# A change to a kernel

A Trainium2 kernel in raw Bass. Each change is traced through the code before it is run; then its result is given, and at the end why.

## The inputs

The reference program's inputs, by name, type and shape:

~~~text
x: float32 [16, 256, 512]
ctx_2048: float32 [16, 256, 512]
mask_Bx1x2048_fk1: float32 [16, 1, 512]
L0_attn_w_q: float32 [512, 2048]
L0_attn_w_kv: float32 [512, 1024]
L0_attn_w_dense: float32 [2048, 512]
L0_xattn_Wq: float32 [256, 256]
L0_xattn_bq: float32 [256]
L0_xattn_Wk: float32 [256, 256]
L0_xattn_bk: float32 [256]
L0_xattn_Wv: float32 [256, 256]
L0_xattn_bv: float32 [256]
L0_ffn_Wg: float32 [8, 512]
L0_ffn_W1: float32 [8, 256, 512]
L0_ffn_W2: float32 [8, 512, 256]
L0_ffn_W3: float32 [8, 256, 512]
L0_ffn_bias: float32 [8]
~~~

## The kernel

This version passes the check below. Parts that the changes do not touch are left out, as marked.

~~~python
from contextlib import ExitStack
import concourse.bass as bass
from concourse import mybir
F32 = mybir.dt.float32
F32R = mybir.dt.float32r
BF16 = mybir.dt.bfloat16
I32 = mybir.dt.int32
ACT = mybir.ActivationFunctionType
ALU = mybir.AluOpType
AX = mybir.AxisListType
P = 128
BANK = 512
# ... lines 13 to 18 left out
def attention_phase(nc, x_rows, w_q, w_kv, w_dense, x1_rows, TOKENS, HIDDEN, SEQ, HEADS, GROUPS):
    D = P
    HALVES = 2
    G = GROUPS // HALVES
    HPG = HEADS // GROUPS
    NH = G * HPG
    TB = BANK // P
    KT = HIDDEN // P
# ... lines 27 to 34 left out
    with ExitStack() as ctx:
        def sb(name, shape, dt=F32):
            return ctx.enter_context(nc.sbuf_tensor(name, shape, dt))
        def psum(name, shape):
            return ctx.enter_context(nc.psum_tensor(name, shape, F32))
        def sem(name):
            return ctx.enter_context(nc.semaphore("a_" + name))
# ... lines 42 to 51 left out
        xn = sb("xn", [P, TB, HIDDEN])
        xT = [sb(f"xT_{s}", [P, KT, BANK], F32R) for s in "hl"]
# ... lines 54 to 59 left out
        ident = sb("ident", [P, P])
# ... lines 61 to 72 left out
        ps_c = psum("ps_c", [P, BANK])
        ps_d = psum("ps_d", [P, BANK])
        consts = sem("consts")
# ... lines 76 to 145 left out
        with nc.Block() as block:
# ... lines 147 to 149 left out
                def load_weights(half, which):
                    for n in which:
                        _high, _low, raw, src = chunks(half)[n]
                        sp.dma_start(raw, src).then_inc(w_loaded[n], 16)
# ... lines 154 to 223 left out
                def exponentials(t, u):
                    s = u % 2
                    act.wait_ge(max_done, UNITS * t + u + 1)
                    nc.scalar.activation(probs[:, s, 0:P], ps_s[s][:, 0:P], ACT.Exp, bias=negmax[:, s, 0:1],
                                         accum_out=rowsum[:, s, 0:1])
                    nc.scalar.activation(probs[:, s, P:3 * P], ps_s[s][:, P:3 * P], ACT.Exp,
                                         bias=negmax[:, s, 1:2], accum_out=rowsum[:, s, 1:2]).then_inc(exp_done, 1)
# ... lines 231 to 234 left out
                def weights_high(half, n):
                    high, _low, raw, _src = chunks(half)[n]
                    act.wait_ge(w_loaded[n], 16 * (half + 1))
                    nc.scalar.activation(high, raw, ACT.Copy).then_inc(w_high, 1)
# ... lines 239 to 285 left out
            def _(dve):
                def low(dst, ps, h):
                    return nc.vector.tensor_tensor(dst, ps, h.bitcast(F32), ALU.subtract)
                def row_stats(t, n):
                    if n == 0:
                        dve.wait_ge(x_loaded, 16 * (t + 1))
                    nc.vector.bn_stats(stats[:, n, :], x_in[:, n, :]).then_inc(stats_done, 1)
# ... lines 293 to 346 left out
                def weights_low(half, n):
                    high, low_part, raw, _src = chunks(half)[n]
                    dve.wait_ge(w_high, half * NCH + n + 1)
                    nc.vector.tensor_tensor(low_part, raw, high.bitcast(F32), ALU.subtract).then_inc(w_low, 1)
# ... lines 351 to 478 left out
                def transposes(t, u):
                    s = u % 2
                    pe.wait_ge(probs_done_first, UNITS * t + u + 1)
                    pe.wait_ge(probs_done, UNITS * t + u + 1)
                    for j in range(3):
                        ins = nc.tensor.transpose(ps_pT[s][:, j * P:(j + 1) * P], probs[:, s, j * P:(j + 1) * P], ident[:])
                    ins.then_inc(pT_filled, 1)
# ... lines 486 to 559 left out
def cross_attention_phase(nc, x1_seq, context_seq, mask, mask_cols, w_qT, b_q, w_kT, b_k, w_vT, b_v, aux_dram, rinv_dram, x2_seq):
    B, C, T = x1_seq.shape
# ... lines 562 to 577 left out
    with ExitStack() as ctx:
        def sb(name, shape, dt=F32):
            return ctx.enter_context(nc.sbuf_tensor("b_" + name, shape, dt))
        def psum(name, shape):
            return ctx.enter_context(nc.psum_tensor("b_" + name, shape, F32))
        def sem(name):
            return ctx.enter_context(nc.semaphore("b_" + name))
# ... lines 585 to 590 left out
        bias = {n: sb(f"bias_{n}", [P, 2]) for n in "qk"}
# ... lines 592 to 594 left out
        xn = sb("xn", [P, CT, T])
        xs = [sb(f"x_{s}", [P, CT, T], F32R) for s in "hl"]
        cs = [sb(f"c_{s}", [P, CT, T], F32R) for s in "hl"]
        raw = {n: sb(f"raw_{n}", [P, 2, T]) for n in "qk"}
# ... lines 599 to 610 left out
        ident = sb("ident", [P, P])
# ... lines 612 to 625 left out
        consts = sem("consts")
# ... lines 627 to 675 left out
        TILES = ["k0", "k1", "q0", "q1"]
# ... lines 677 to 699 left out
        def tile_no(b, name):
# ... lines 701 to 709 left out
        SCORES = {"prologue": [("M", q, k, p) for q in (2, 3) for k in range(TBL) for p in range(2)],
# ... lines 711 to 719 left out
        SLOTS = {k: slots(k) for k in SCORES}
# ... lines 721 to 723 left out
        def user_before(where, before, fill):
            i = SCORES[where].index(fill)
            mine = SLOTS[where][i]
# ... lines 727 to 748 left out
        with nc.Block() as block:
# ... lines 750 to 900 left out
            def _(pool):
# ... lines 902 to 939 left out
                def rows(seq, b, j):
# ... lines 941 to 1007 left out
            def _(act):
# ... lines 1009 to 1022 left out
                def normalised(b):
# ... lines 1024 to 1026 left out
                    for k in range(CT):
                        nc.scalar.activation(xn[:, k, :], x_in[:, k, :], ACT.Identity, bias=shift[:, k:k + 1],
                                             scale=rstd[:, k:k + 1]).then_inc(xn_done, 1)
# ... lines 1030 to 1090 left out
            def _(dve):
                dve.wait_ge(w_loaded, 16 * 20)
                for n, name in enumerate("qk"):
                    dve.wait_ge(w_high, n + 1)
                    for k in range(CT):
                        for p in range(2):
                            cols = (slice(None), k, slice(p * P, (p + 1) * P))
                            ins = nc.vector.tensor_tensor(
# ... lines 1099 to 1159 left out
                def split_maxima(g):
                    highs, lows = (nm_split[:, :, :, s, :].rearrange("t k i p -> t k p i") for s in range(2))
# ... lines 1162 to 1165 left out
                def reciprocal(g):
                    dve.wait_ge(sums_loaded, 16 * (g + 1))
                    nc.vector.reciprocal(rsum[:], sums[:]).then_inc(r_step, 1)
                    dve.wait_ge(r_step, g + 1)
# ... lines 1170 to 1209 left out
            def _(pe):
# ... lines 1211 to 1264 left out
                def max_scores(where, before, b, q, k, p):
# ... lines 1266 to 1269 left out
                    for i in range(2):
                        rows = slice(SIDE * i, SIDE * i + MAXROWS)
# ... lines 1272 to 1274 left out
                def exp_scores(where, before, b, q, k, p):
# ... lines 1276 to 1278 left out
                    for i in range(2):
                        rows = slice(SIDE * i, SIDE * i + EXPROWS)
# ... lines 1281 to 1335 left out
def in_steps(eng, steps, step, first=2, last=2):
# ... lines 1337 to 1350 left out
def experts_scratch(nc):
    E, T, H = 8, 4096, 512
    return [nc.dram_tensor("rows_by_expert", [E * (T + P) + P, H + 4], F32, kind="Internal").ap()]
def experts_phase(nc, out, w_gT, w_13T, w_2T, bias, rows):
    GT, H = BANK, out.shape[1]
    GROUPS = (out.shape[0] - P) // GT
    x2_rows = out[0:GROUPS * GT].rearrange("(g n) h -> g n h", n=GT)
    T = GROUPS * GT
    E = w_gT.shape[1]
    FF = w_2T.shape[1]
    TB = GT // P
    KT = H // P
    FT = FF // P
    assert GT == BANK and 2 * FF == BANK and H == BANK and E == GROUPS
    REGION = T + P
    PAD_ROW = E * REGION
    W0, W1, BEST, TOKEN, ROW = H, H + 1, H + 2, H + 3, H + 4
    TILES = 2 * T // P + E - 1
    PASSES = ((0, 0), (0, 1), (1, 0))
    with ExitStack() as ctx:
        def sb(name, shape, dt=F32):
            return ctx.enter_context(nc.sbuf_tensor("c_" + name, shape, dt))
        def early(tensors, place_of):
            with ExitStack() as at_first:
# ... lines 1375 to 1384 stand in the diff
        w2_loaded = ctx.enter_context(nc.semaphore("c_w2_loaded"))
        ident = sb("ident", [P, P])
        tile_expert = sb("tile_expert", [P, TILES])
# ... lines 1388 to 1406 stand in the diff
            return ctx.enter_context(nc.sbuf_tensor("r_" + name, shape, dt))
        def psum(name, shape):
# ... lines 1409 to 1415 stand in the diff
        minus_half = sb("minus_half", [P, TB])
        stats = sb("stats", [P, GROUPS, TB, 6])
        mv = sb("mv", [P, GROUPS, TB, 2])
        rstd = sb("rstd", [P, GROUPS, TB])
        shift = sb("shift", [P, GROUPS, TB])
# ... lines 1421 to 1452 stand in the diff
        n_tiles = sb("n_tiles", [P, E])
        first_tile = sb("first_tile", [P, E + 1])
        more_rows = sb("more_rows", [P, E, STEPS])
        tile_row = sb("tile_row", [P, TILES])
        tile_first = sb("tile_first", [P, TILES])
        tile_used = sb("tile_used", [P, TILES])
        tile_opens = sb("tile_opens", [P, TILES])
# ... lines 1460 to 1467 stand in the diff
        wg_high = sem("wg_high")
        wg_low = sem("wg_low")
        x2_loaded = [sem(f"x2_loaded{i}") for i in range(6)]
        w13_loaded = sem("w13_loaded")
        w13_high = sem("w13_high")
# ... lines 1473 to 1480 left out
        xT_low = sem("xT_low")
        logits_out = sem("logits_out")
        logits_copied = sem("logits_copied")
        logits_done = sem("logits_done")
        ez_done = sem("ez_done")
        route = sem("route")
        chosen_done = sem("chosen_done")
        counted = sem("counted")
        placed = sem("placed")
        scattered = [sem(f"scattered{i}") for i in range(6)]
        pads_placed = sem("pads_placed")
        padded = [sem(f"padded{i}") for i in range(2)]
        pad_tile_out = sem("pad_tile_out")
        spare_cleared = sem("spare_cleared")
        table = sem("table")
# ... lines 1496 to 1504 stand in the diff
            @block.sync
            def _(sp):
                def load(G):
                    sp.dma_start(group_rows(G)[:, :, 0:H], x2_rows[G].rearrange("(n p) h -> p n h", p=P)).then_inc(x2_loaded[SLOTS[G]], 16)
                load(0)
                sp.dma_start(wg_raw[:], w_gT.rearrange("(k p) e -> p k e", p=P)).then_inc(small_loaded, 16)
# ... lines 1511 to 1522 stand in the diff
                for e in range(0, E, 2):
                    r = sp.value_load(pad_row_int[0:1, e:e + 1], min_val=e * REGION, max_val=e * REGION + T)
                    sp.dma_start(rows[bass.ds(r, P), :], pad_rows[:]).then_inc(padded[0], 16)
                sp.wait_ge(pad_tile_out, 16)
                sp.wait_ge(spare_cleared, 16)
                sp.wait_ge(padded[0], 16 * E // 2)
# ... lines 1529 to 1534 stand in the diff
                nc.gpsimd.memset(minus_half[:], -0.5).then_inc(consts, 1)
                nc.gpsimd.memset(ones_bf[:], 1.0).then_inc(consts, 1)
                nc.gpsimd.memset(before_bf[:], 1.0).then_inc(consts, 1)
# ... lines 1538 to 1546 stand in the diff
                    pool.wait_ge(aggr_done, TB * (G + 1))
                    nc.gpsimd.tensor_scalar(rstd[:, G], mv[:, G, :, 1], LN_EPS, None, ALU.add).then_inc(norm_step, 1)
                    pool.wait_ge(norm_step, 3 * G + 1)
                    nc.gpsimd.tensor_tensor(rstd[:, G], rstd[:, G], minus_half[:], ALU.pow).then_inc(norm_step, 1)
                    pool.wait_ge(norm_step, 3 * G + 2)
                    nc.gpsimd.tensor_tensor(shift[:, G], mv[:, G, :, 0], rstd[:, G], ALU.mult).then_inc(norm_step, 1)
# ... lines 1553 to 1564 stand in the diff
                                        pattern=[[1, P]], channel_multiplier=-1).then_inc(consts, 1)
                nc.gpsimd.affine_select(out=lower[:], in_=lower[:], compare_op=ALU.is_gt, fill=0.0, base=0,
# ... lines 1567 to 1591 stand in the diff
                        nc.scalar.activation(group_rows(G)[:, n, 0:H], group_rows(G)[:, n, 0:H], ACT.Identity,
                                             bias=shift[:, G, n:n + 1], scale=rstd[:, G, n:n + 1]).then_inc(xn_done, 1)
                def highs(G):
                    if G >= 2:
                        act.wait_ge(logits_out, G - 1)
# ... lines 1597 to 1626 stand in the diff
                    act.dma_start(rows[bass.ds(r, P), :], pad_rows[:]).then_inc(padded[1], 16)
            @block.vector
            def _(dve):
                steps = [0]
                v = nc.vector
                def then(ins):
                    steps[0] += 1
                    ins.then_inc(route, 1)
                    dve.wait_ge(route, steps[0])
                def row_stats(G):
                    dve.wait_ge(x2_loaded[SLOTS[G]], 16 * uses(G))
                    for n in range(TB):
                        v.bn_stats(stats[:, G, n, :], group_rows(G)[:, n, 0:H]).then_inc(stats_done, 1)
                    dve.wait_ge(stats_done, TB * (G + 1))
                    for n in range(TB):
                        v.bn_aggr(mv[:, G, n, :], stats[:, G, n, :]).then_inc(aggr_done, 1)
                def lows(G):
                    for j in range(KT):
# ... lines 1645 to 1716 stand in the diff
                                     times_128[:, None, :].to_broadcast([P, E, STEPS]), ALU.is_gt))
                v.memset(first_tile[:, 0:1], 0.0)
                then(v.tensor_reduce(n_tiles[:], more_rows[:], AX.X, ALU.add))
                for e in range(E):
                    then(v.tensor_tensor(first_tile[:, e + 1:e + 2], first_tile[:, e:e + 1], n_tiles[:, e:e + 1], ALU.add))
                then(v.tensor_tensor(started[:], tile_no[:, :, None].to_broadcast([P, TILES, E - 1]),
                                     first_tile[:, None, 1:E].to_broadcast([P, TILES, E - 1]), ALU.is_ge))
                then(v.tensor_reduce(tile_expert[:], started[:], AX.X, ALU.add))
# ... lines 1725 to 1729 left out
                then(v.tensor_tensor(tile_opens[:], tile_first[:], tile_used[:], ALU.mult))
                then(v.tensor_scalar(tile_opens[:], tile_opens[:], 0.0, None, ALU.is_equal))
                for i in range(2):
                    then(v.tensor_scalar(sent[:, i, :], halves[:, 1 - i:1 - i + TILES], -16.0, None, ALU.add))
                    then(v.tensor_tensor(sent[:, i, :], sent[:, i, :], tile_opens[:], ALU.mult))
                    then(v.tensor_scalar(sent_before[:, i, :], sent[:, i, :], 16.0, None, ALU.add))
                then(v.tensor_scalar(tile_row[:], tile_expert[:], float(REGION), -float(PAD_ROW), ALU.mult, ALU.add))
# ... lines 1737 to 1747 stand in the diff
                        ins.then_inc(xT_filled, 1)
                def logits(G):
                    pe.wait_ge(xT_low, KT * (G + 1))
                    for j in range(KT):
                        for m, (a, c) in enumerate(PASSES):
                            ins = nc.tensor.matmul(ps_rT[:], wg[a][:, j, :], xT[G % 2][c][:, j, :],
# ... lines 1754 to 1790 stand in the diff
        def sb(name, shape, dt=F32):
            return ctx.enter_context(nc.sbuf_tensor("e_" + name, shape, dt))
        def psum(name, shape):
            return ctx.enter_context(nc.psum_tensor("e_" + name, shape, F32))
        def sem(name):
            return ctx.enter_context(nc.semaphore("e_" + name))
        row = [sb(f"row{i}", [P, ROW]) for i in range(2)]
        xT = [sb(f"xT_{s}", [P, 2, KT, P], F32R) for s in "hl"]
# ... lines 1799 to 1806 left out
        weight = [sb(f"weight{i}", [P, 1]) for i in range(2)]
        place = [sb(f"place{i}", [P, 1]) for i in range(2)]
        place_int = [sb(f"place_int{i}", [P, 1], I32) for i in range(2)]
# ... lines 1810 to 1812 left out
        ps_y = [psum(f"ps_y{i}", [P, H]) for i in range(2)]
# ... lines 1814 to 1817 left out
        h_filled = sem("h_filled")
        gate_done = sem("gate_done")
# ... lines 1820 to 1826 stand in the diff
        y_copied = sem("y_copied")
        y_out = [sem(f"y_out{i}") for i in range(2)]
# ... lines 1829 to 1831 left out
        with nc.Block() as block:
            @block.sync
            def _(sp):
                def tile(u, t, i):
# ... lines 1836 to 1839 left out
                    sp.dma_start(row[i][:], rows[bass.ds(r, P), :]).then_inc(row_loaded[i], 16)
                in_steps(sp, TILES, tile, last=1)
            @block.gpsimd
            def _(pool):
                def add_to_tokens(u, i):
# ... lines 1845 to 1848 left out
                    nc.gpsimd.indirect_dma_start(out, bass.IndirectOffsetOnAxis(place_int[i][:], 0), y[i][:], None,
                                                 compute_op=ALU.add).then_inc(y_out[i], 16)
# ... lines 1851 to 1853 left out
                for n in range(2):
                    nc.gpsimd.dma_start(tag[n][:], ident[:, 0:1]).then_inc(y_out[n], 16)
# ... lines 1856 to 1860 left out
            def _(act):
                def high(u, i):
                    act.wait_ge(x_transposed, u + 1)
                    nc.scalar.activation(xT[0][:, i], ps_x[i][:], ACT.Copy).then_inc(x_high, 1)
                def gT_copy(u):
                    act.wait_ge(g_transposed, u + 1)
                    nc.scalar.activation(gT[:], ps_g[:], ACT.Copy).then_inc(gT_done, 1)
                def tile(u, t, i):
                    if not isinstance(u, int) or u:
                        gT_copy(u - 1)
                    if not isinstance(u, int) or u < TILES - 1:
                        high(u + 1, 1 - i)
                    act.wait_ge(h_filled, u + 1)
# ... lines 1874 to 1885 stand in the diff
            def _(dve):
                S = 3
                def low(u, i):
                    dve.wait_ge(x_high, u + 1)
                    nc.vector.tensor_tensor(xT[1][:, i], ps_x[i][:], xT[0][:, i].bitcast(F32), ALU.subtract).then_inc(x_low, 1)
                def meta(u, t, i):
                    expert = tile_expert[:, u:u + 1] if isinstance(u, int) else tile_expert[:, bass.ds(u, 1)]
                    v = nc.vector
                    dve.wait_ge(row_loaded[i], 16 * (t + 1))
                    v.tensor_tensor(is_best[:], row[i][:, BEST:BEST + 1], expert, ALU.is_equal).then_inc(which, 1)
                    v.tensor_tensor(not_best[:], row[i][:, BEST:BEST + 1], expert, ALU.not_equal).then_inc(which, 1)
                    dve.wait_ge(which, S * u + 2)
                    v.tensor_tensor(best_weight[:], row[i][:, W0:W0 + 1], is_best[:], ALU.mult).then_inc(which, 1)
                    v.tensor_copy(place[i][:], row[i][:, TOKEN:TOKEN + 1])
                    dve.wait_ge(which, S * u + 3)
                    v.scalar_tensor_tensor(weight[i][:], row[i][:, W1:W1 + 1], not_best[:], best_weight[:],
                                           ALU.mult, ALU.add).then_inc(meta_done, 1)
                def y_copy(u, t, i):
                    if not isinstance(u, int) or u >= 2:
                        dve.wait_ge(y_out[i], 16 * t + 16)
                    nc.vector.tensor_copy(place_int[i][:], place[i][:]).then_inc(place_done, 1)
                    dve.wait_ge(y_filled, u + 1)
                    nc.vector.tensor_copy(y[i][:], ps_y[i][:]).then_inc(y_copied, 1)
                def tile(u, t, i):
# ... lines 1910 to 1915 left out
                    nc.vector.scalar_tensor_tensor(g[:], ps_h[i][:, FF:], weight[i][:], gate[:], ALU.mult,
                                                   ALU.mult).then_inc(g_done, 1)
# ... lines 1918 to 1923 left out
                def weights_low(e):
                    dve.wait_ge(w13_high, e - SPLIT_FIRST + 1)
                    nc.vector.tensor_tensor(w13[1][:, e], w13[1][:, e].bitcast(F32), w13[0][:, e].bitcast(F32),
                                            ALU.subtract).then_inc(w13_low, 1)
# ... lines 1928 to 1934 left out
                def transposes(u, t, i):
                    pe.wait_ge(row_loaded[i], 16 * (t + 1))
                    for j in range(KT):
                        ins = nc.tensor.transpose(ps_x[i][:, j, :], row[i][:, j * P:(j + 1) * P], ident[:])
                    ins.then_inc(x_transposed, 1)
# ... lines 1940 to 1990 left out
def decoder_layer(nc, x, context, mask, mask_cols, a_wq, a_wkv, a_wd, x_wq, x_bq, x_wk, x_bk, x_wv, x_bv,
                  f_wg, f_w13, f_w2, f_bias, out):
    B, S, H = x.shape
    GROUPS = 4
# ... lines 1995 to 2004 left out
def kernel(**inputs):
# ... lines 2006 to 2009 left out
    B, S, H = a["x"].shape
    C = a["L0_xattn_Wq"].shape[0]
# ... lines 2012 to 2040 left out
~~~

## The check

Each version is built for the chip and then run in the instruction-level simulator with its race detector on. The run must end, and the outputs must be finite and agree with the reference within bounds. A version can fail by a data race, a semaphore race, a deadlock, NaN or inf, wrong values, a read of memory that it has not written, or a refusal by the build. The simulator fills memory that was never written with NaN and refuses most reads of bytes that still belong to an earlier tile.

## Change 1, to the kernel above

~~~diff
--- before.py
+++ after.py
@@ -1375,10 +1375,10 @@
                 early_ones = [at_first.enter_context(nc.sbuf_tensor("c_" + name, shape, dt)) for name, shape, dt in tensors]
             return *early_ones, sb(*place_of)
         w13_high = sb("w13_h", [P, E, KT, 2 * FF], F32R)
-        SPLIT_FIRST = E // 2
+        RAW_FIRST, SPLIT_FIRST = E // 2, 2
         w13_raw, xn_b, above, equal, logits_T, started, w13_low = early([
-            ("w13_raw", [P, SPLIT_FIRST, KT, 2 * FF], F32), ("xn_b", [P, 2 * TB, ROW], F32), ("above", [P, 2 * TB, E, E], F32),
-            ("equal", [P, 2 * TB, E, E], F32), ("logits_T", [E, GT], F32), ("started", [P, TILES, E - 1], F32)], ("w13_l", [P, E, KT, 2 * FF], F32R))
+            ("w13_raw", [P, RAW_FIRST, KT, 2 * FF], F32), ("xn_b", [P, 2 * TB, ROW], F32), ("above", [P, TB, E, E], F32),
+            ("equal", [P, TB, E, E], F32), ("logits_T", [E, GT], F32), ("started", [P, TILES, E - 1], F32)], ("w13_l", [P, E, KT, 2 * FF], F32R))
         w13 = [w13_high, w13_low]
         *xT_parts, w2 = early([(f"xT{i}_{s}", [P, KT, GT], F32R) for i in range(2) for s in "hl"], ("w2", [P, E, FT, H]))
         xT = [xT_parts[0:2], xT_parts[2:4]]
@@ -1388,19 +1388,16 @@
         tile_expert_int = sb("tile_expert_int", [P, TILES], I32)
         tile_row_int = sb("tile_row_int", [P, TILES], I32)
         sent_before = sb("sent_before", [P, 2, TILES], I32)
-        route_tokens(nc, x2_rows, out, w_gT, w_13T, w_2T, bias, rows, w13, w13_raw, SPLIT_FIRST, xn_b, above, equal, logits_T, started, xT, w2,
+        route_tokens(nc, x2_rows, out, w_gT, w_13T, w_2T, bias, rows, w13, w13_raw, RAW_FIRST, SPLIT_FIRST, xn_b, above, equal, logits_T, started, xT, w2,
                      w2_loaded, ident, tile_expert, tile_expert_int, tile_row_int, sent_before,
                      GROUPS, GT, TB, KT, FT, T, H, E, REGION, PAD_ROW, W0, W1, BEST, TOKEN, ROW, TILES, PASSES)
-        run_experts(nc, rows, out, w_13T, w13, SPLIT_FIRST, w2, w2_loaded, ident, tile_expert, tile_expert_int, tile_row_int, sent_before,
+        run_experts(nc, rows, out, w_13T, w13, RAW_FIRST, SPLIT_FIRST, w2, w2_loaded, ident, tile_expert, tile_expert_int, tile_row_int, sent_before,
                     KT, FT, FF, H, E, W0, W1, BEST, TOKEN, ROW, TILES, PASSES)
-def route_tokens(nc, x2_rows, out, w_gT, w_13T, w_2T, bias, rows, w13, w13_raw, SPLIT_FIRST, xn_b, above, equal, logits_T, started, xT, w2, w2_loaded,
+def route_tokens(nc, x2_rows, out, w_gT, w_13T, w_2T, bias, rows, w13, w13_raw, RAW_FIRST, SPLIT_FIRST, xn_b, above, equal, logits_T, started, xT, w2, w2_loaded,
                  ident, tile_expert, tile_expert_int, tile_row_int, sent_before,
                  GROUPS, GT, TB, KT, FT, T, H, E, REGION, PAD_ROW, W0, W1, BEST, TOKEN, ROW, TILES, PASSES):
-    BATCHES = [(0,), (1, 2), (3, 4), (5, 6), (7,)]
     SLOTS = {0: 5, 1: 0, 2: 1, 3: 2, 4: 3, 5: 4, 6: 5, 7: 0}
-    LAST_OF = {batch[-1]: b for b, batch in enumerate(BATCHES)}
-    BB = 2 * TB
-    STATS_AHEAD, APPLY_AHEAD = 3, 2
+    STATS_AT = {2: 6, 3: 7}
     assert GROUPS == 8
     with ExitStack() as ctx:
         def sb(name, shape, dt=F32):
@@ -1409,7 +1406,7 @@
             return ctx.enter_context(nc.psum_tensor("r_" + name, shape, F32))
         def sem(name):
             return ctx.enter_context(nc.semaphore("r_" + name))
-        xn = [sb("xn_a", [P, BB, ROW]), xn_b, sb("xn_c", [P, BB, ROW])]
+        xn = [sb("xn_a", [P, 2 * TB, ROW]), xn_b, sb("xn_c", [P, 2 * TB, ROW])]
         wg_raw = sb("wg_raw", [P, KT, E])
         wg = [sb(f"wg_{s}", [P, KT, E], F32R) for s in "hl"]
         bias_b = sb("bias_b", [P, E])
@@ -1421,32 +1418,32 @@
         STEPS = T // P
         HALF_TILES = (TILES + 1) // 2
         assert TILES == 2 * HALF_TILES - 1
-        NUMS = E + BB + STEPS + TILES + 2 * HALF_TILES
+        NUMS = E + TB + STEPS + TILES + 2 * HALF_TILES
         nums_int = sb("nums_int", [P, NUMS], I32)
         nums = sb("nums", [P, NUMS])
         expert_no = nums[:, 0:E]
-        token_in_batch = nums[:, E:E + BB]
-        times_128 = nums[:, E + BB:E + BB + STEPS]
-        tile_no = nums[:, E + BB + STEPS:E + BB + STEPS + TILES]
-        halves = nums[:, E + BB + STEPS + TILES:]
+        token_in_group = nums[:, E:E + TB]
+        times_128 = nums[:, E + TB:E + TB + STEPS]
+        tile_no = nums[:, E + TB + STEPS:E + TB + STEPS + TILES]
+        halves = nums[:, E + TB + STEPS + TILES:]
         region_row = sb("region_row", [P, E])
         next_row = sb("next_row", [P, E])
         lower = sb("lower", [P, E, E])
         before_bf = sb("before_bf", [P, P], BF16)
         ones_bf = sb("ones_bf", [P, P], BF16)
-        chosen_bf = {n: sb(f"chosen{n}_bf", [P, n + 1, E], BF16) for n in (TB, BB)}
-        ez = sb("ez", [P, BB, E])
-        sig = sb("sig", [P, BB, E])
-        score = sb("score", [P, BB, E])
-        rank = sb("rank", [P, BB, E])
-        total = sb("total", [P, BB])
-        inv = sb("inv", [P, BB])
-        weight = sb("weight", [P, BB, E])
-        is_rank = sb("is_rank", [P, BB, 2, E])
-        picked = sb("picked", [P, BB, 2, E])
-        place = sb("place", [P, BB, E])
-        place_rank = sb("place_rank", [P, BB, 2])
-        place_int = [sb(f"place_int{b}", [P, BB, 2], I32) for b in range(len(BATCHES))]
+        chosen_bf = sb("chosen_bf", [P, TB + 1, E], BF16)
+        ez = sb("ez", [P, TB, E])
+        sig = sb("sig", [P, TB, E])
+        score = sb("score", [P, TB, E])
+        rank = sb("rank", [P, TB, E])
+        total = sb("total", [P, TB])
+        inv = sb("inv", [P, TB])
+        weight = sb("weight", [P, TB, E])
+        is_rank = sb("is_rank", [P, TB, 2, E])
+        picked = sb("picked", [P, TB, 2, E])
+        place = sb("place", [P, TB, E])
+        place_rank = sb("place_rank", [P, TB, 2])
+        place_int = [sb(f"place_int{G}", [P, TB, 2], I32) for G in range(GROUPS)]
         pad_rows = sb("pad_rows", [P, ROW])
         pad_row_int = sb("pad_row_int", [P, E], I32)
         n_rows = sb("n_rows", [P, E])
@@ -1460,8 +1457,8 @@
         sent = sb("sent", [P, 2, TILES])
         ps_x = [psum(f"ps_x{i}", [P, BANK]) for i in range(4)]
         ps_rT = psum("ps_rT", [E, GT])
-        ps_r = psum("ps_r", [P, BB, E])
-        ps_c = psum("ps_c", [P, BB + 1, E])
+        ps_r = psum("ps_r", [P, TB, E])
+        ps_c = psum("ps_c", [P, TB + 1, E])
         consts = sem("consts")
         numbers = sem("numbers")
         small_loaded = sem("small_loaded")
@@ -1496,9 +1493,6 @@
         def group_rows(G):
             slot = SLOTS[G]
             return xn[slot // 2][:, slot % 2 * TB:(slot % 2 + 1) * TB, :]
-        def batch_rows(b):
-            slot = SLOTS[BATCHES[b][0]]
-            return xn[slot // 2][:, slot % 2 * TB:slot % 2 * TB + len(BATCHES[b]) * TB, :]
         def uses(G):
             return sum(SLOTS[g] == SLOTS[G] for g in range(G + 1))
         with nc.Block() as block:
@@ -1511,12 +1505,15 @@
                 sp.dma_start(bias_b[:], bias.to_broadcast([P, E])).then_inc(small_loaded, 16)
                 for G in range(1, 6):
                     load(G)
-                sp.wait_ge(scattered[SLOTS[6]], 16 * 2 * TB)
-                load(6)
+                for e in range(RAW_FIRST):
+                    raw = w13_raw[:, e] if e < SPLIT_FIRST else w13[1][:, e].bitcast(F32)
+                    sp.dma_start(raw, w_13T[e].rearrange("(k p) f -> p k f", p=P)).then_inc(w13_loaded, 16)
+                for G in (6, 7):
+                    sp.wait_ge(scattered[SLOTS[G]], 16 * 2 * TB)
+                    load(G)
+                sp.wait_ge(numbers, 7)
                 sp.dma_start(rows[PAD_ROW:PAD_ROW + P], pad_rows[:]).then_inc(pad_tile_out, 16)
                 sp.dma_start(out[T:T + P], pad_rows[:, 0:H]).then_inc(spare_cleared, 16)
-                sp.wait_ge(scattered[SLOTS[7]], 16 * 2 * TB)
-                load(7)
                 sp.wait_ge(logits_out, GROUPS)
                 sp.dma_start(w2[:], w_2T.rearrange("e (k p) h -> p e k h", p=P)).then_inc(w2_loaded, 16)
                 sp.wait_ge(pads_placed, 1)
@@ -1529,6 +1526,7 @@
                 sp.wait_ge(padded[1], 16 * E // 2)
                 for G in (6, 7, 2, 3, 4, 5):
                     sp.wait_ge(scattered[SLOTS[G]], 16 * 2 * TB * uses(G))
+                sp.wait_ge(w13_loaded, 16 * RAW_FIRST)
             @block.gpsimd
             def _(pool):
                 nc.gpsimd.memset(ident[:], 0.0).then_inc(consts, 1)
@@ -1538,9 +1536,8 @@
                 nc.gpsimd.memset(lower[:], 1.0).then_inc(consts, 1)
                 nc.gpsimd.memset(pad_rows[:, 0:BEST], 0.0).then_inc(consts, 1)
                 nc.gpsimd.memset(pad_rows[:, BEST:TOKEN], -1.0).then_inc(consts, 1)
-                nc.gpsimd.memset(chosen_bf[TB][:], 0.0).then_inc(consts, 1)
-                nc.gpsimd.memset(chosen_bf[BB][:], 0.0).then_inc(consts, 1)
-                pool.wait_ge(consts, 9)
+                nc.gpsimd.memset(chosen_bf[:], 0.0).then_inc(consts, 1)
+                pool.wait_ge(consts, 8)
                 nc.gpsimd.affine_select(out=ident[:], in_=ident[:], compare_op=ALU.not_equal, fill=1.0, base=0,
                                         pattern=[[-1, P]], channel_multiplier=1).then_inc(consts, 1)
                 def shifts(G):
@@ -1553,12 +1550,10 @@
                     pool.wait_ge(norm_step, 3 * G + 3)
                     nc.gpsimd.tensor_scalar(shift[:, G], shift[:, G], -1.0, None, ALU.mult).then_inc(shift_done, 1)
                 def send(G):
-                    b = next(b for b, batch in enumerate(BATCHES) if G in batch)
-                    n0 = BATCHES[b].index(G) * TB
-                    pool.wait_ge(placed, b + 1)
+                    pool.wait_ge(placed, G + 1)
                     for n in range(TB):
                         for k in range(2):
-                            nc.gpsimd.indirect_dma_start(rows, bass.IndirectOffsetOnAxis(place_int[b][:, n0 + n, k:k + 1], 0),
+                            nc.gpsimd.indirect_dma_start(rows, bass.IndirectOffsetOnAxis(place_int[G][:, n, k:k + 1], 0),
                                                          group_rows(G)[:, n, :], None).then_inc(scattered[SLOTS[G]], 16)
                 shifts(0)
                 nc.gpsimd.affine_select(out=before_bf[:], in_=before_bf[:], compare_op=ALU.is_gt, fill=0.0, base=0,
@@ -1567,25 +1562,24 @@
                                         pattern=[[1, E], [-1, E]], channel_multiplier=0).then_inc(consts, 1)
                 shifts(1)
                 at = 0
-                for step, count, per_partition in ((1, E, 0), (P, BB, 1), (P, STEPS, 0), (1, TILES, 0)):
+                for step, count, per_partition in ((1, E, 0), (P, TB, 1), (P, STEPS, 0), (1, TILES, 0)):
                     nc.gpsimd.iota(nums_int[:, at:at + count], pattern=[[step, count]], base=0,
                                    channel_multiplier=per_partition).then_inc(numbers, 1)
                     at += count
                 nc.gpsimd.iota(nums_int[:, at:at + 2 * HALF_TILES], pattern=[[16, HALF_TILES], [0, 2]], base=16,
                                channel_multiplier=0).then_inc(numbers, 1)
-                shifts(2)
-                shifts(3)
+                for G in range(2, 6):
+                    shifts(G)
                 send(0)
-                for G in (4, 5, 6):
-                    shifts(G)
                 send(1)
+                send(2)
+                shifts(6)
+                send(3)
                 shifts(7)
-                for G in range(2, GROUPS):
+                for G in range(4, GROUPS):
                     send(G)
             @block.scalar
             def _(act):
-                for e in range(SPLIT_FIRST):
-                    act.dma_start(w13_raw[:, e], w_13T[e].rearrange("(k p) f -> p k f", p=P)).then_inc(w13_loaded, 16)
                 def apply(G):
                     act.wait_ge(shift_done, G + 1)
                     for n in range(TB):
@@ -1597,30 +1591,41 @@
                     for j in range(KT):
                         act.wait_ge(xT_filled, KT * G + j + 1)
                         nc.scalar.activation(xT[G % 2][0][:, j, :], ps_x[j][:], ACT.Copy).then_inc(xT_high, 1)
+                def copy_logits(G):
+                    act.wait_ge(logits_out, G + 1)
+                    if G:
+                        act.wait_ge(logits_done, G)
+                    nc.scalar.activation(logits_T[:], ps_rT[:], ACT.Copy).then_inc(logits_copied, 1)
+                def exponentials(G):
+                    act.wait_ge(logits_done, G + 1)
+                    if G:
+                        act.wait_ge(chosen_done, G)
+                    nc.scalar.activation(ez[:], ps_r[:], ACT.Exp, scale=-1.0).then_inc(ez_done, 1)
+                def weights_high(e):
+                    act.wait_ge(w13_loaded, 16 * RAW_FIRST)
+                    nc.scalar.activation(w13[0][:, e], w13_raw[:, e], ACT.Copy).then_inc(w13_high, 1)
                 apply(0)
                 act.wait_ge(small_loaded, 32)
                 nc.scalar.activation(wg[0][:], wg_raw[:], ACT.Copy).then_inc(wg_high, 1)
                 apply(1)
                 highs(0)
                 for G in range(GROUPS):
-                    act.wait_ge(logits_out, G + 1)
-                    if G:
-                        act.wait_ge(logits_done, G)
-                    nc.scalar.activation(logits_T[:], ps_rT[:], ACT.Copy).then_inc(logits_copied, 1)
-                    if G < GROUPS - 1:
-                        highs(G + 1)
-                    if G in LAST_OF:
-                        b = LAST_OF[G]
-                        nb = TB * len(BATCHES[b])
-                        act.wait_ge(logits_done, G + 1)
-                        if b:
-                            act.wait_ge(placed, b)
-                        nc.scalar.activation(ez[:, 0:nb], ps_r[:, 0:nb], ACT.Exp, scale=-1.0).then_inc(ez_done, 1)
-                    if G + APPLY_AHEAD < GROUPS:
-                        apply(G + APPLY_AHEAD)
-                    if G < SPLIT_FIRST:
-                        act.wait_ge(w13_loaded, 16 * SPLIT_FIRST)
-                        nc.scalar.activation(w13[0][:, G], w13_raw[:, G], ACT.Copy).then_inc(w13_high, 1)
+                    if G == 0:
+                        apply(2)
+                        apply(3)
+                    copy_logits(G)
+                    if G == 0:
+                        highs(1)
+                    exponentials(G)
+                    if G == 0:
+                        apply(4)
+                        apply(5)
+                    if G in (4, 5):
+                        apply(G + 2)
+                    if G + 2 < GROUPS:
+                        highs(G + 2)
+                    if 1 <= G <= SPLIT_FIRST:
+                        weights_high(G - 1)
                 act.wait_ge(pads_placed, 1)
                 for e in range(1, E, 2):
                     r = act.value_load(pad_row_int[0:1, e:e + 1], min_val=e * REGION, max_val=e * REGION + T)
@@ -1645,72 +1650,70 @@
                         dve.wait_ge(xT_high, KT * G + j + 1)
                         v.tensor_tensor(xT[G % 2][1][:, j, :], ps_x[j][:], xT[G % 2][0][:, j, :].bitcast(F32),
                                         ALU.subtract).then_inc(xT_low, 1)
-                def w13_low_part(e):
+                def weights_low(e):
                     dve.wait_ge(w13_high, e + 1)
                     v.tensor_tensor(w13[1][:, e], w13_raw[:, e], w13[0][:, e].bitcast(F32), ALU.subtract).then_inc(w13_low, 1)
-                def choose(b):
-                    nb = TB * len(BATCHES[b])
-                    n = slice(0, nb)
-                    mine = score[:, n, :, None].to_broadcast([P, nb, E, E])
-                    other = score[:, n, None, :].to_broadcast([P, nb, E, E])
-                    dve.wait_ge(ez_done, b + 1)
-                    then(v.tensor_scalar(ez[:, n], ez[:, n], 1.0, None, ALU.add))
-                    then(v.reciprocal(sig[:, n], ez[:, n]))
-                    then(v.tensor_tensor(score[:, n], sig[:, n], bias_b[:, None, :].to_broadcast([P, nb, E]), ALU.add))
-                    v.tensor_tensor(above[:, n], other, mine, ALU.is_gt)
-                    then(v.tensor_tensor(equal[:, n], other, mine, ALU.is_equal))
-                    then(v.tensor_tensor(equal[:, n], equal[:, n], lower[:, None, :, :].to_broadcast([P, nb, E, E]), ALU.mult))
-                    then(v.tensor_tensor(above[:, n], above[:, n], equal[:, n], ALU.add))
-                    then(v.tensor_reduce(rank[:, n], above[:, n], AX.X, ALU.add))
-                    v.tensor_scalar(chosen_bf[nb][:, n, :], rank[:, n], 1.5, None, ALU.is_lt).then_inc(chosen_done, 1)
-                def place_rows(b):
-                    nb = TB * len(BATCHES[b])
-                    n = slice(0, nb)
-                    x = batch_rows(b)
+                def choose(G):
+                    mine = score[:, :, :, None].to_broadcast([P, TB, E, E])
+                    other = score[:, :, None, :].to_broadcast([P, TB, E, E])
+                    dve.wait_ge(ez_done, G + 1)
+                    then(v.tensor_scalar(ez[:], ez[:], 1.0, None, ALU.add))
+                    then(v.reciprocal(sig[:], ez[:]))
+                    then(v.tensor_tensor(score[:], sig[:], bias_b[:, None, :].to_broadcast([P, TB, E]), ALU.add))
+                    v.tensor_tensor(above[:], other, mine, ALU.is_gt)
+                    then(v.tensor_tensor(equal[:], other, mine, ALU.is_equal))
+                    then(v.tensor_tensor(equal[:], equal[:], lower[:, None, :, :].to_broadcast([P, TB, E, E]), ALU.mult))
+                    then(v.tensor_tensor(above[:], above[:], equal[:], ALU.add))
+                    then(v.tensor_reduce(rank[:], above[:], AX.X, ALU.add))
+                    v.tensor_scalar(chosen_bf[:, 0:TB, :], rank[:], 1.5, None, ALU.is_lt).then_inc(chosen_done, 1)
+                def place_rows(G):
+                    x = group_rows(G)
                     for r in range(2):
-                        v.tensor_scalar(is_rank[:, n, r, :], rank[:, n], float(r), None, ALU.is_equal)
-                    then(v.scalar_tensor_tensor(weight[:, n], rank[:, n], 1.5, sig[:, n], ALU.is_lt, ALU.mult))
-                    then(v.tensor_reduce(total[:, n], weight[:, n], AX.X, ALU.add))
-                    then(v.reciprocal(inv[:, n], total[:, n]))
-                    then(v.tensor_tensor(weight[:, n], weight[:, n], inv[:, n, None].to_broadcast([P, nb, E]), ALU.mult))
-                    then(v.tensor_tensor(picked[:, n], is_rank[:, n], weight[:, n, None, :].to_broadcast([P, nb, 2, E]), ALU.mult))
-                    then(v.tensor_reduce(x[:, :, W0:W1 + 1], picked[:, n], AX.X, ALU.add))
-                    then(v.tensor_tensor(place[:, n], is_rank[:, n, 0, :], expert_no[:, None, :].to_broadcast([P, nb, E]), ALU.mult))
-                    then(v.tensor_reduce(x[:, :, BEST], place[:, n], AX.X, ALU.add))
-                    v.tensor_scalar(x[:, :, TOKEN], token_in_batch[:, n], float(GT * BATCHES[b][0]), None, ALU.add)
-                    dve.wait_ge(counted, b + 1)
-                    then(v.tensor_tensor(place[:, n], ps_c[:, n, :], next_row[:, None, :].to_broadcast([P, nb, E]), ALU.add))
-                    then(v.tensor_tensor(picked[:, n], is_rank[:, n], place[:, n, None, :].to_broadcast([P, nb, 2, E]), ALU.mult))
-                    then(v.tensor_reduce(place_rank[:, n], picked[:, n], AX.X, ALU.add))
-                    then(v.tensor_tensor(next_row[:], next_row[:], ps_c[:, nb, :], ALU.add))
-                    v.tensor_copy(place_int[b][:, n], place_rank[:, n]).then_inc(placed, 1)
-                for G in range(2):
-                    row_stats(G)
+                        v.tensor_scalar(is_rank[:, :, r, :], rank[:], float(r), None, ALU.is_equal)
+                    then(v.scalar_tensor_tensor(weight[:], rank[:], 1.5, sig[:], ALU.is_lt, ALU.mult))
+                    then(v.tensor_reduce(total[:], weight[:], AX.X, ALU.add))
+                    then(v.reciprocal(inv[:], total[:]))
+                    then(v.tensor_tensor(weight[:], weight[:], inv[:, :, None].to_broadcast([P, TB, E]), ALU.mult))
+                    then(v.tensor_tensor(picked[:], is_rank[:], weight[:, :, None, :].to_broadcast([P, TB, 2, E]), ALU.mult))
+                    then(v.tensor_reduce(x[:, :, W0:W1 + 1], picked[:], AX.X, ALU.add))
+                    then(v.tensor_tensor(place[:], is_rank[:, :, 0, :], expert_no[:, None, :].to_broadcast([P, TB, E]), ALU.mult))
+                    then(v.tensor_reduce(x[:, :, BEST], place[:], AX.X, ALU.add))
+                    v.tensor_scalar(x[:, :, TOKEN], token_in_group, float(GT * G), None, ALU.add)
+                    dve.wait_ge(counted, G + 1)
+                    then(v.tensor_tensor(place[:], ps_c[:, 0:TB, :], next_row[:, None, :].to_broadcast([P, TB, E]), ALU.add))
+                    then(v.tensor_tensor(picked[:], is_rank[:], place[:, :, None, :].to_broadcast([P, TB, 2, E]), ALU.mult))
+                    then(v.tensor_reduce(place_rank[:], picked[:], AX.X, ALU.add))
+                    then(v.tensor_tensor(next_row[:], next_row[:], ps_c[:, TB, :], ALU.add))
+                    v.tensor_copy(place_int[G][:], place_rank[:]).then_inc(placed, 1)
+                def constants():
+                    dve.wait_ge(numbers, 5)
+                    v.tensor_copy(nums[:], nums_int[:]).then_inc(numbers, 1)
+                    dve.wait_ge(numbers, 6)
+                    dve.wait_ge(consts, 11)
+                    v.tensor_scalar(region_row[:], expert_no, float(REGION), None, ALU.mult)
+                    v.tensor_scalar(next_row[:], expert_no, float(REGION), None, ALU.mult)
+                    v.memset(times_128[:, 0:1], -1.0)
+                    v.tensor_scalar(pad_rows[:, TOKEN:ROW], token_in_group[:, 0:1], float(T), None, ALU.add).then_inc(numbers, 1)
+                    dve.wait_ge(numbers, 7)
+                row_stats(0)
+                row_stats(1)
                 dve.wait_ge(wg_high, 1)
                 v.tensor_tensor(wg[1][:], wg_raw[:], wg[0][:].bitcast(F32), ALU.subtract).then_inc(wg_low, 1)
                 row_stats(2)
-                for G in range(GROUPS + 1):
-                    if G < GROUPS:
-                        lows(G)
-                    if G == 0:
-                        dve.wait_ge(numbers, 5)
-                        v.tensor_copy(nums[:], nums_int[:]).then_inc(numbers, 1)
-                        dve.wait_ge(numbers, 6)
-                        dve.wait_ge(consts, 12)
-                        v.tensor_scalar(region_row[:], expert_no, float(REGION), None, ALU.mult)
-                        v.tensor_scalar(next_row[:], expert_no, float(REGION), None, ALU.mult)
-                        v.memset(times_128[:, 0:1], -1.0)
-                        v.tensor_scalar(pad_rows[:, TOKEN:ROW], token_in_batch[:, 0:1], float(T), None, ALU.add).then_inc(numbers, 1)
-                        dve.wait_ge(numbers, 7)
-                    if G - 1 in LAST_OF:
-                        choose(LAST_OF[G - 1])
-                    if G + STATS_AHEAD < GROUPS:
-                        row_stats(G + STATS_AHEAD)
-                    if 1 <= G <= SPLIT_FIRST:
-                        w13_low_part(G - 1)
-                    if G - 1 in LAST_OF:
-                        place_rows(LAST_OF[G - 1])
-                dve.wait_ge(placed, len(BATCHES))
+                row_stats(3)
+                lows(0)
+                constants()
+                row_stats(4)
+                row_stats(5)
+                lows(1)
+                for G in range(GROUPS):
+                    choose(G)
+                    place_rows(G)
+                    if G + 2 < GROUPS:
+                        lows(G + 2)
+                    if G in STATS_AT:
+                        row_stats(STATS_AT[G])
+                dve.wait_ge(placed, GROUPS)
                 v.tensor_copy(pad_row_int[:], next_row[:]).then_inc(pads_placed, 1)
                 then(v.tensor_tensor(n_rows[:], next_row[:], region_row[:], ALU.subtract))
                 then(v.tensor_tensor(more_rows[:], n_rows[:, :, None].to_broadcast([P, E, STEPS]),
@@ -1737,11 +1740,15 @@
                 then(v.scalar_tensor_tensor(tile_row[:], tile_first[:], float(P), tile_row[:], ALU.mult, ALU.add))
                 then(v.tensor_tensor(tile_row[:], tile_row[:], tile_used[:], ALU.mult))
                 then(v.tensor_scalar(tile_row_int[:], tile_row[:], float(PAD_ROW), None, ALU.add))
+                for e in range(SPLIT_FIRST):
+                    weights_low(e)
                 dve.wait_ge(w13_low, SPLIT_FIRST)
             @block.tensor
             def _(pe):
                 def transposes(G):
                     pe.wait_ge(xn_done, TB * (G + 1))
+                    if G:
+                        pe.wait_ge(xT_low, KT * G)
                     for j in range(KT):
                         for n in range(TB):
                             ins = nc.tensor.transpose(ps_x[j][:, n * P:(n + 1) * P], group_rows(G)[:, n, j * P:(j + 1) * P], ident[:])
@@ -1754,37 +1761,36 @@
                                                    start=(j == 0 and m == 0), stop=(j == KT - 1 and m == 2))
                     ins.then_inc(logits_out, 1)
                 def logits_rows(G):
-                    b = next(b for b, batch in enumerate(BATCHES) if G in batch)
-                    n0 = BATCHES[b].index(G) * TB
-                    if b and n0 == 0:
-                        pe.wait_ge(ez_done, b)
+                    if G:
+                        pe.wait_ge(ez_done, G)
                     pe.wait_ge(logits_copied, G + 1)
                     for n in range(TB):
-                        ins = nc.tensor.transpose(ps_r[:, n0 + n, :], logits_T[:, n * P:(n + 1) * P], ident[0:E, 0:E])
+                        ins = nc.tensor.transpose(ps_r[:, n, :], logits_T[:, n * P:(n + 1) * P], ident[0:E, 0:E])
                     ins.then_inc(logits_done, 1)
-                def count(b):
-                    nb = TB * len(BATCHES[b])
-                    chosen = chosen_bf[nb]
-                    pe.wait_ge(chosen_done, b + 1)
-                    nc.tensor.matmul(ps_c[:, 0:nb + 1, :], before_bf[:], chosen[:], start=True, stop=False)
-                    for s in range(1, nb + 1):
-                        ins = nc.tensor.matmul(ps_c[:, s:nb + 1, :], ones_bf[:], chosen[:, 0:nb + 1 - s, :],
-                                               start=False, stop=(s == nb))
+                def count(G):
+                    if G:
+                        pe.wait_ge(placed, G)
+                    pe.wait_ge(chosen_done, G + 1)
+                    nc.tensor.matmul(ps_c[:], before_bf[:], chosen_bf[:], start=True, stop=False)
+                    for n in range(1, TB + 1):
+                        ins = nc.tensor.matmul(ps_c[:, n:TB + 1, :], ones_bf[:], chosen_bf[:, 0:TB + 1 - n, :],
+                                               start=False, stop=(n == TB))
                     ins.then_inc(counted, 1)
-                pe.wait_ge(consts, 10)
+                pe.wait_ge(consts, 9)
                 transposes(0)
                 pe.wait_ge(wg_low, 1)
-                for G in range(GROUPS):
+                logits(0)
+                transposes(1)
+                logits_rows(0)
+                pe.wait_ge(consts, 11)
+                for G in range(1, GROUPS):
+                    if G + 1 < GROUPS:
+                        transposes(G + 1)
+                    count(G - 1)
                     logits(G)
-                    if G - 1 in LAST_OF:
-                        if G == 1:
-                            pe.wait_ge(consts, 12)
-                        count(LAST_OF[G - 1])
-                    if G < GROUPS - 1:
-                        transposes(G + 1)
                     logits_rows(G)
-                count(LAST_OF[GROUPS - 1])
-def run_experts(nc, rows, out, w_13T, w13, SPLIT_FIRST, w2, w2_loaded, ident, tile_expert, tile_expert_int, tile_row_int, sent_before,
+                count(GROUPS - 1)
+def run_experts(nc, rows, out, w_13T, w13, RAW_FIRST, SPLIT_FIRST, w2, w2_loaded, ident, tile_expert, tile_expert_int, tile_row_int, sent_before,
                 KT, FT, FF, H, E, W0, W1, BEST, TOKEN, ROW, TILES, PASSES):
     LAST_ROW = rows.shape[0] - P
     with ExitStack() as ctx:
@@ -1820,7 +1826,7 @@
         g_done = sem("g_done")
         g_transposed = sem("g_transposed")
         gT_done = sem("gT_done")
-        w13_loaded = {e: sem(f"w13_loaded{e}") for e in range(SPLIT_FIRST, E)}
+        w13_loaded = {e: sem(f"w13_loaded{e}") for e in range(RAW_FIRST, E)}
         w13_high = sem("w13_high")
         w13_low = sem("w13_low")
         y_filled = sem("y_filled")
@@ -1874,12 +1880,17 @@
                     nc.scalar.activation(gate[:], ps_h[i][:, 0:FF], ACT.Silu).then_inc(gate_done, 1)
                     if isinstance(u, int) and SPLIT_FIRST <= u + 2 < E:
                         weights_high(u + 2)
+                    if isinstance(u, int) and RAW_FIRST + 2 + u < E:
+                        load_weights(RAW_FIRST + 2 + u)
                 def weights_high(e):
-                    act.wait_ge(w13_loaded[e], 16)
+                    if e >= RAW_FIRST:
+                        act.wait_ge(w13_loaded[e], 16)
                     nc.scalar.activation(w13[0][:, e], w13[1][:, e].bitcast(F32), ACT.Copy).then_inc(w13_high, 1)
-                for e in range(SPLIT_FIRST, E):
+                def load_weights(e):
                     act.dma_start(w13[1][:, e].bitcast(F32), w_13T[e].rearrange("(k p) f -> p k f", p=P)).then_inc(w13_loaded[e], 16)
                 high(0, 0)
+                load_weights(RAW_FIRST)
+                load_weights(RAW_FIRST + 1)
                 in_steps(act, TILES, tile, first=E, last=3)
                 gT_copy(TILES - 1)
             @block.vector
~~~

### Trace

**Step 1. The hunks in order.**
- `early(...)`: `RAW_FIRST, SPLIT_FIRST = 4, 2`. `above` and `equal` shrink to TB. `w13_raw` keeps 4 experts.
- Signatures: `RAW_FIRST` is added. `BATCHES`, `LAST_OF`, `BB` go and `STATS_AT` comes.
- Route tensors: `nums`, `chosen_bf`, `ez`…`place_rank` become TB wide, with 8 `place_int`. `ps_r` is [P,4,8] and `ps_c` is [P,5,8].
- SP: issues the four `w13_loaded` DMAs, waits `numbers` 7 and waits `w13_loaded` at the end.
- Pool: one memset fewer, iota count TB, new `shifts`/`send` order.
- ACT: `copy_logits`, `exponentials`, `weights_high`, new order.
- DVE: per-group `choose`/`place_rows`, new order, `weights_low` at the end.
- PE: `xT_low` wait in `transposes`, `placed` wait in `count`, new order.
- `run_experts`: semaphores for e = 4..7, staged `load_weights`, `weights_high` from expert 2.

**Step 2. Aliased bytes.** With KT = 4 and 2*FF = 512, one expert takes 8192 B and w13_l takes 65536 B if an expert is 4*512*4 = 8192 B times 8. An error of arithmetic would matter here, so it is redone in step 3.

**Step 3. Redone.** 4*512*4 = 8192 B per expert, so w13_l is 65536 B and `w13_raw` is 32768 B. `xn_b` is 8*516*4 = 16512, `above` and `equal` are 1024 each, `logits_T` 2048, `started` 71*7*4 = 1988. The sum is 55364, below 65536. Do loads of experts 2 and 3 through `w13[1][:, e]` land on `xn_b`? They fill bytes 16384..32767 of the region, which are the unused half of `w13_raw`; `xn_b` begins at 32768. They are later read under the same name `w13[1]`, and experts 0 and 1 are read as `w13_raw`. No foreign bytes are touched.

**Step 4. Constants.** Pool memsets ident, minus_half, ones_bf, before_bf, lower, pad_rows twice and chosen_bf: 8, matching `wait_ge(consts, 8)`. The ident select makes 9 (PE waits 9), before_bf 10, lower 11 (DVE and PE wait 11). Iotas: 4 + 1 = 5, and DVE adds 2, giving 7. SP's read of `pad_rows` follows `numbers` 7, whose DVE writer had waited for consts 11, so both memsets and the token column are covered.

**Step 5. PE, ACT and DVE start.** ACT runs apply(0), wg high, apply(1), highs(0). PE runs transposes(0) at xn_done 4. DVE runs stats 0, 1, wg low, stats 2, 3, lows(0). PE logits(0) needs xT_low 4, then transposes(1) needs xn_done 8 and xT_low 4. ACT apply(2), apply(3) need aggr_done 12 and 16; stats 2 and 3 precede lows(0), and pool runs shifts 2..5 before any send. copy_logits(0) meets logits_out 1, and PE logits_rows(0) meets logits_copied 1. highs(1) feeds lows(1). The chain advances.

**Step 6. PE at G = 1.** transposes(2) needs xn_done 12 and xT_low 8, both met. count(0) needs chosen_done 1; choose(0) follows lows(1) and needs ez_done 1, which exponentials(0) gives from logits_done 1. logits(1) has xT_low 8. logits_rows(1) needs logits_copied 2. Is ACT stuck before copy_logits(1)? It runs apply(4), apply(5) (stats 4 and 5 precede lows(1)) and highs(2), whose xT_filled 9..12 was issued before count(0). It is not stuck.

**Step 7. Middle trips.** PE G = 2: transposes(3) needs xT_low 12, from lows(2) after place_rows(0), which needs counted 1; given. ACT weights_high(0) waits `w13_loaded` 64; SP issues all four before its first scattered wait. It reaches 64 only when all four landed, so shared counting is sound.

**Step 8. Slot reuse.** load(6) waits scattered[5] 128, from send(0); load(7) waits scattered[0] 128, from send(1). Pool does send 0, 1, 2, then shifts(6). row_stats(6) follows place_rows(2), so placed 3 is already raised and send(2) is not blocked. row_stats(7) after G = 3 needs only send(1). send(3) needs placed 4, raised before row_stats(7). scattered 128 for group 0 follows from placed 1, hence after transposes(0) and apply(0) used those rows.

**Step 9. Last trips.** PE G = 5: transposes(6) needs apply(6), which follows exponentials(4), fed by logits_rows(4) in PE G = 4. G = 6: transposes(7) needs apply(7) after exponentials(5), fed by logits_rows(5), and xT_low 28 from lows(6) at DVE G = 4. highs(7) needs logits_out 6, from PE G = 5. G = 7 runs count(6), logits(7), logits_rows(7), then count(7). No cycle appears.

**Step 10. Reuse of single buffers.**
- `ps_x`: transposes(G) waits xT_low KT*G, and each low follows its high, so both readers are done.
- `ps_rT`: logits(G) comes after logits_rows(G-1), which waited logits_copied G.
- `logits_T`: copy_logits(G) waits logits_done G.
- `ps_r`: logits_rows waits ez_done G.
- `ez`: the old wait on `placed` is now chosen_done G; place_rows reads `sig`, not `ez`, so that is enough.
- `ps_c`: count waits placed G, after the `ps_c[:, TB, :]` read.
- `chosen_bf`: choose(G) comes after place_rows(G-1) waited counted G.
- `xT[G%2]`: highs(G) waits logits_out G-1, and the low write follows xT_high.

**Step 11. PSUM rule in count.** Does reusing one `chosen_bf` spoil the sum? The start=True matmul covers all TB+1 slots, then n = 1..4 adds `chosen_bf[:, 0:5-n]` into slots n..4. The Trainium skill's PSUM page says the first matmul clears the bits and writes, and later ones add. Slot 4 receives groups 0..3 once each, and column 4 stays zero. Tokens are 128n + p + 512G, correct per group. If small PSUM tensors shared a bank, logits_rows against the `ps_c` reads would overlap in the passing code too; the allocator is not printed.

**Step 12. End of route.** weights_low(0), (1) wait w13_high 1 and 2 and subtract elementwise in place, as before. SP holds the block for w13_loaded 64, so experts 2 and 3 have landed.

**Step 13. Experts.** Loads 4 and 5 at the start, 6 at u = 0, 7 at u = 1; highs for e = 2..7 at u = 0..5. For e = 7, weights_high runs at u = 5, after its load. The semaphore keys 4..7 exist. Experts 4..7 overwrite the `xn_b` bytes only after SP waited for all scatters. The callers of DVE `weights_low` and the PE waits on `w13_low` are left out; the visible count `e - SPLIT_FIRST + 1` starts at 1 for e = 2 and fits the new base.

**Step 14. Weighing.** No fault was found. The riskiest new access is the load of experts 2 and 3 into `w13[1]` during routing, closed by the 32768 B reservation and `sp.wait_ge(w13_loaded, 16 * RAW_FIRST)`. What remains is the unseen use of `SPLIT_FIRST`. The version is expected to pass.

Verdict before the run: it passes the check (chance of passing: 87 in 100).

### Result

The version passed the check.

## Why change 1 passed

A near version read memory that it had not written, or went out of bounds:

~~~text
RuntimeError: Attempt to read data for sbuf tensor c_w13_l (id: 90) accessed memory that's potentially conflicting with
  - c_w13_raw (line 1375, 
~~~

From that version to this one:

~~~diff
--- before.py
+++ after.py
@@ -1507,5 +1507,6 @@
                     load(G)
                 for e in range(RAW_FIRST):
-                    sp.dma_start(w13_raw[:, e], w_13T[e].rearrange("(k p) f -> p k f", p=P)).then_inc(w13_loaded, 16)
+                    raw = w13_raw[:, e] if e < SPLIT_FIRST else w13[1][:, e].bitcast(F32)
+                    sp.dma_start(raw, w_13T[e].rearrange("(k p) f -> p k f", p=P)).then_inc(w13_loaded, 16)
                 for G in (6, 7):
                     sp.wait_ge(scattered[SLOTS[G]], 16 * 2 * TB)
~~~

The fragile place is the four early weight loads. `RAW_FIRST` is 4 but `SPLIT_FIRST` is 2, so routing splits only experts 0 and 1, reading them as `w13_raw`. The expert phase runs `weights_high(e)` from expert 2 and reads `w13[1][:, e]`. Experts 2 and 3 must therefore be loaded under that name, and `raw = w13_raw[:, e] if e < SPLIT_FIRST else w13[1][:, e].bitcast(F32)` does so.

The near version loaded all four into `w13_raw[:, e]`. Its message says a read of `c_w13_l` met memory potentially conflicting with `c_w13_raw`: the bytes still belonged to the earlier tensor. The message does not print the instruction; the likely reader is the Copy in the expert phase's `weights_high` for expert 2. The rule comes from the check's statement and the message, not from a skill page.

The new destination harms nobody. In allocation order experts 2 and 3 occupy bytes 16384 to 32767 of the shared region, the unused half of `w13_raw`, and `xn_b` starts at 32768. `sp.wait_ge(w13_loaded, 16 * RAW_FIRST)` holds the routing block until all 64 counts have arrived, since `weights_high` in the expert phase skips its own wait for experts 2 and 3; ACT's wait for 64 in the routing `weights_high` already covers them too.

If both tensors share a base, as the message suggests, the near version's bytes on a chip would be the same; not run.

The trace in hindsight. Step 3 decided it: "later read under the same name `w13[1]`".

Step 14 is right that the reservation and `sp.wait_ge(w13_loaded, 16 * RAW_FIRST)` make the load into `w13[1]` safe, but it does not say that loading under that name is itself what is needed: the near version keeps both and fails for want of the `raw = ...` line.

Step 8 is false in "needs only send(1)": `load(7)` stands behind `load(6)`, whose wait for 128 also needs send(0).

Step 13 is false in "Experts 4..7 overwrite the `xn_b` bytes": `xn_b` spans 32768 to 49279 and expert 7 starts at 57344, so only 4, 5 and 6 touch it.

Step 11's bank placement is a guess about an allocator not printed. Step 13 rests on left-out callers; the pass settles the `SPLIT_FIRST` doubt in the simulator only.

To carry over. When a change splits one limit into a load limit and a processing limit over aliased SBUF tensors, check for each index that the load writes under the name its later reader uses, and that a wait covers the load once the reader's own wait is dropped.
